# A change to a kernel

A Trainium2 kernel in Tile. Each change is traced through the code before it is run; then its result is given, and at the end why.

## The inputs

From the reference program:

~~~python
kernel_name = 'mk_seq_postln_d1_jaxref_r4_7253f3'
~~~

The reference program's inputs, by name, type and shape:

~~~text
L0_attn_x: float32 [8, 1024, 256]
L0_attn_Wq: float32 [256, 256]
L0_attn_bq: float32 [256]
L0_attn_Wk: float32 [256, 256]
L0_attn_bk: float32 [256]
L0_attn_Wv: float32 [256, 256]
L0_attn_bv: float32 [256]
L0_attn_Wo: float32 [256, 256]
L0_attn_bo: float32 [256]
L0_attn_ln_g: float32 [256]
L0_attn_ln_b: float32 [256]
L0_ffn_ln1_g: float32 [256]
L0_ffn_ln1_b: float32 [256]
L0_ffn_w1: float32 [1024, 256]
L0_ffn_b1: float32 [1024]
L0_ffn_ln2_g: float32 [1024]
L0_ffn_ln2_b: float32 [1024]
L0_ffn_w2: float32 [256, 1024]
L0_ffn_b2: float32 [256]
~~~

## The kernel

This version passes the check below.

~~~python
from contextlib import ExitStack
import concourse.bass as bass
import concourse.tile as tile
from concourse import mybir
from concourse.masks import make_identity
from concourse._compat import with_exitstack
F32 = mybir.dt.float32
I32 = mybir.dt.int32
F32R = mybir.dt.float32r
AF = mybir.ActivationFunctionType
ALU = mybir.AluOpType
AX = mybir.AxisListType
P = 128
EPS = 1e-5
XBUFS = 9
BANKS = {"tp": 1, "w": 3, "ph": 2, "pf": 2}
LAG = 6
RING = 10
ROUND = 12582912.0
@with_exitstack
def attn_ffn_postln_kernel(
    ctx: ExitStack,
    tc: tile.TileContext,
    x: bass.AP,
    wqkv: bass.AP,
    wo: bass.AP,
    w1: bass.AP,
    w2: bass.AP,
    rows: bass.AP,
    cols: bass.AP,
    out: bass.AP,
):
    nc = tc.nc
    B, N, C = x.shape
    HID = w1.shape[1]
    D = 16
    H = C // D
    KC = C // P
    HC = HID // P
    NT = N // P
    G = 4
    NB = NT // G
    TB = G * P
    const = ctx.enter_context(tc.tile_pool(name="const", bufs=1))
    xpool = ctx.enter_context(tc.tile_pool(name="xpool", bufs=XBUFS))
    small = ctx.enter_context(tc.tile_pool(name="small", bufs=4))
    big = ctx.enter_context(tc.tile_pool(name="big", bufs=1))
    ps = ctx.enter_context(tc.tile_pool(name="ps", bufs=2, space=bass.MemoryType.PSUM))
    wqkv_sb = const.tile([P, KC, 3 * C], F32, name="wqkv_sb")
    wo_sb = const.tile([P, KC, C], F32, name="wo_sb")
    t1 = const.tile([P, KC, HID], F32R, name="t1")
    t2 = const.tile([P, HC, C + 2], F32R, name="t2")
    rows_sb = const.tile([P, 3, C], F32, name="rows_sb")
    cols_sb = const.tile([P, cols.shape[1]], F32, name="cols_sb")
    blocks = [(b, g) for b in range(B) for g in range(NB)]
    xs = {}
    def of_block(dram, i):
        b, g = blocks[i]
        return dram[b].rearrange("(p t) c -> p t c", p=P)[:, g * G : (g + 1) * G, :]
    def load(i):
        if i < len(blocks):
            xs[i] = xpool.tile([P, G, C], F32, tag="x", name=f"x_{i}")
            nc.sync.dma_start(xs[i], of_block(x, i))
    w3 = wqkv.rearrange("(k p) o -> p k o", p=P)
    bkv = const.tile([P, 2 * KC], F32, name="bkv")
    b1 = const.tile([P, HC], F32, name="b1")
    load(0)
    nc.scalar.dma_start(wqkv_sb[:, :, C : 2 * C], w3[:, :, C : 2 * C])
    with nc.allow_non_contiguous_dma("vectors of 512 and 1024"):
        nc.gpsimd.dma_start(bkv, rows[C : 3 * C].rearrange("(i p) -> p i", p=P))
    nc.sync.dma_start(wqkv_sb[:, :, 0:C], w3[:, :, 0:C])
    nc.gpsimd.dma_start(rows_sb[:, 0, :], rows[0:C].partition_broadcast(P))
    load(1)
    nc.sync.dma_start(cols_sb, cols)
    nc.sync.dma_start(wo_sb, wo.rearrange("(k p) o -> p k o", p=P))
    nc.sync.dma_start(wqkv_sb[:, :, 2 * C :], w3[:, :, 2 * C :])
    load(2)
    nc.sync.dma_start(
        rows_sb[:, 1:3, :].rearrange("p a c -> p (a c)"),
        rows[3 * C : 5 * C].partition_broadcast(P),
    )
    with nc.allow_non_contiguous_dma("vectors of 512 and 1024"):
        nc.sync.dma_start(b1, rows[5 * C :].rearrange("(i p) -> p i", p=P))
    bq_b, bo_b, b2_b = rows_sb[:, 0, :], rows_sb[:, 1, :], rows_sb[:, 2, :]
    ln_g, ln_b = cols_sb[:, 0:2], cols_sb[:, 2:4]
    ln1_g, ln1_b = cols_sb[:, 4:6], cols_sb[:, 6:8]
    ln2_g, ln2_b = cols_sb[:, 8:16], cols_sb[:, 16:24]
    ident = const.tile([P, P], F32, name="ident")
    make_identity(nc, ident)
    ones = const.tile([P, P], F32, name="ones")
    nc.vector.memset(ones, 1.0)
    mhalf = const.tile([P, 2 * G], F32, name="mhalf")
    nc.vector.memset(mhalf, -0.5)
    pick = const.tile([2, 2, P], F32, name="pick")
    for i in range(2):
        nc.vector.tensor_scalar(pick[:, i, :], ones[:2, :], ident[:2, i : i + 1], None, ALU.mult)
    mask = const.tile([P, P], F32, name="mask")
    nc.gpsimd.memset(mask, 1.0)
    mask3 = mask.rearrange("p (h d) -> p h d", d=D)
    nc.gpsimd.affine_select(
        out=mask3, in_=mask3, compare_op=ALU.is_ge, fill=0.0, base=0,
        pattern=[[-D, P // D], [0, D]], channel_multiplier=1,
    )
    nc.gpsimd.affine_select(
        out=mask3, in_=mask3, compare_op=ALU.is_ge, fill=0.0, base=D - 1,
        pattern=[[D, P // D], [0, D]], channel_multiplier=-1,
    )
    def finish_all(steps):
        while True:
            try:
                next(steps)
            except StopIteration as end:
                return end.value
    def power(v, name):
        n = v.shape[1]
        y = small.tile([P, 2 * G], F32, tag="ny", name=f"ny_{name}")[:, :n]
        t = small.tile([P, 2 * G], F32, tag="nt", name=f"nt_{name}")[:, :n]
        nc.gpsimd.tensor_tensor(y, v, mhalf[:, :n], ALU.pow)
        yield LAG
        nc.vector.tensor_tensor(t, y, y, ALU.mult)
        yield
        nc.vector.scalar_tensor_tensor(t, t, -0.5, v, ALU.mult, ALU.mult)
        yield
        nc.vector.scalar_tensor_tensor(y, t, 1.5, y, ALU.add, ALU.mult)
        return y
    gs1 = const.tile([P, KC], F32, name="gs1")
    inv2 = const.tile([P, 1], F32, name="inv2")
    bh = const.tile([P, HC], F32, name="bh")
    shift = const.tile([P, 1], F32, name="shift")
    gm = const.tile([P, HC], F32, name="gm")
    g2sum = const.tile([P, C], F32, name="g2sum")
    bout = const.tile([P, C], F32, name="bout")
    w1s, w2s = (
        [big.tile([P, 2 * TB], F32, tag="u", bufs=RING, name=f"{name}_{i}") for i in range(2)]
        for name in ("w1", "w2")
    )
    for k in range(KC):
        nc.sync.dma_start(w1s[k], w1[k * P : (k + 1) * P, :])
    load(3)
    for k in range(2):
        nc.sync.dma_start(
            w2s[k].rearrange("p (j c) -> p j c", c=C),
            w2.rearrange("(j p) c -> p j c", p=P)[:, 4 * k : 4 * k + 4, :],
        )
    for i in range(4, XBUFS):
        load(i)
    def quantise(parts, t_sb, inv, name):
        part = small.tile([P, 2], F32, tag="part", name=f"part_{name}")
        for i, w in enumerate(parts):
            yield
            size = big.tile([P, 2 * TB], F32, tag="u", bufs=RING, name=f"size_{name}_{i}")
            nc.scalar.activation(size, w, AF.Abs, accum_out=part[:, i : i + 1])
        yield
        one = small.tile([P, 1], F32, tag="one", name=f"one_{name}")
        nc.vector.tensor_reduce(one, part, AX.X, ALU.add)
        yield
        total = ps.tile([P, TB], F32, tag="tp", bufs=1, name=f"total_{name}")
        nc.tensor.matmul(total[:, 0:1], ones, one, start=True, stop=True)
        mean = small.tile([P, 1], F32, tag="mean", name=f"mean_{name}")
        nc.vector.tensor_scalar(mean, total[:, 0:1], 1.0 / (C * HID), 1e-5, ALU.mult, ALU.max)
        scale = small.tile([P, 1], F32, tag="scale", name=f"scale_{name}")
        nc.vector.reciprocal(scale, mean)
        nc.vector.reciprocal(inv, scale)
        for i, w in enumerate(parts):
            yield
            nc.scalar.activation(w, w, AF.Copy, scale=scale)
            yield
            for c in range(0, 2 * TB, TB):
                piece = w[:, c : c + TB]
                nc.vector.tensor_scalar(piece, piece, 1.0, ROUND, ALU.min, ALU.add)
                nc.vector.tensor_scalar(t_sb(i, c), piece, -ROUND, -1.0, ALU.add, ALU.max)
                yield
    def rows_of(w, vecs, n, name):
        m = vecs(0).shape[1]
        pr = ps.tile([P, TB], F32, tag="tp", bufs=1, name=f"pr_{name}")
        for j in range(n):
            nc.tensor.matmul(pr[:m, :C], vecs(j), w(j), start=(j == 0), stop=(j == n - 1))
        row = big.tile([P, TB], F32, tag="u", bufs=RING, name=f"row_{name}")[:m, :C]
        nc.vector.tensor_copy(row, pr[:m, :C])
        yield
        pb = ps.tile([P, 2, C], F32, tag="tp", bufs=1, name=f"pb_{name}")
        for i in range(m):
            nc.tensor.matmul(
                pb[:, i, :], pick[:m, i, :], row, start=(i == 0), stop=(i == m - 1),
                skip_group_check=True,
            )
        return pb
    def prepare1():
        inv1 = const.tile([P, 1], F32, name="inv1")
        yield from quantise(w1s, lambda k, c: t1[:, k, c : c + TB], inv1, "w1")
        nc.vector.tensor_scalar(gs1, ln1_g, inv1, None, ALU.mult)
        yield
        pb = ps.tile([P, TB], F32, tag="tp", bufs=1, name="pb1")
        for j in range(HC):
            for k in range(KC):
                nc.tensor.matmul(
                    pb[:, j : j + 1], t1[:, k, j * P : (j + 1) * P].bitcast(F32),
                    ln1_b[:, k : k + 1], start=(j == 0 and k == 0),
                    stop=(j == HC - 1 and k == KC - 1), skip_group_check=True,
                )
        nc.vector.scalar_tensor_tensor(bh, pb[:, 0:HC], inv1, b1, ALU.mult, ALU.add)
    def prepare2():
        yield from quantise(w2s, lambda i, c: t2[:, 4 * i + c // C : 4 * i + c // C + 2, :C], inv2, "w2")
        yield
        gb = cols_sb[:, 8:24].rearrange("p (v j) -> p v j", v=2)
        pg = yield from rows_of(
            lambda j: t2[:, j, :C].bitcast(F32), lambda j: gb[:, :, j], HC, "2"
        )
        nc.vector.tensor_copy(g2sum, pg[:, 0, :])
        nc.vector.scalar_tensor_tensor(bout, pg[:, 1, :], inv2, b2_b, ALU.mult, ALU.add)
        yield
        power = const.tile([P, HC], F32, name="power")
        nc.vector.tensor_scalar(
            power.bitcast(I32), ln2_g.bitcast(I32), -0x800000, None, ALU.bitwise_and
        )
        nc.vector.tensor_scalar(
            gm.bitcast(I32), ln2_g.bitcast(I32), 0x7FFFFF, 0x3F800000,
            ALU.bitwise_and, ALU.bitwise_or,
        )
        inv = const.tile([P, HC], F32, name="inv_gm")
        nc.vector.reciprocal(inv, gm)
        nc.vector.tensor_copy(t2[:, :, C], inv)
        nc.vector.tensor_tensor(t2[:, :, C + 1], inv, t2[:, :, C].bitcast(F32), ALU.subtract)
        for j in range(HC):
            if j % 2 == 0:
                yield
            nc.vector.tensor_scalar(
                t2[:, j, :C], t2[:, j, :C].bitcast(F32), power[:, j : j + 1], None, ALU.mult
            )
    rs2_all = const.tile([P, B * NT], F32, name="rs2_all")
    wo_c = const.tile([P, KC, C], F32, name="wo_c")
    crow = const.tile([P, C], F32, name="crow")
    def prepare0():
        yield
        pc = yield from rows_of(
            lambda k: wo_sb[:, k, :], lambda k: ln_b[:, k : k + 1], KC, "0"
        )
        nc.vector.tensor_tensor(crow, pc[:, 0, :], bo_b, ALU.add)
        yield
        pm = ps.tile([P, TB], F32, tag="tp", bufs=1, name="ps_mean")
        for k in range(KC):
            nc.vector.tensor_scalar(
                wo_c[:, k, :], wo_sb[:, k, :], ln_g[:, k : k + 1], None, ALU.mult
            )
            nc.tensor.matmul(
                pm[:, 0:C], ones, wo_c[:, k, :], start=(k == 0), stop=(k == KC - 1)
            )
        for k in range(KC):
            nc.vector.scalar_tensor_tensor(
                wo_c[:, k, :], pm[:, 0:C], -1.0 / C, wo_c[:, k, :], ALU.mult, ALU.add
            )
    order = ctx.enter_context(tc.manual_schedule())
    xT, q, qT, ekT, ek, pa = {}, {}, {}, {}, {}, {}
    es, mb, z, mx, a0, aT, sT, sm = {}, {}, {}, {}, {}, {}, {}, {}
    ys, mvo = {}, {}
    def x_of(i):
        return xs[i]
    at = ["tp"]
    def bank(name):
        return ps.tile([P, TB], F32, tag=at[0], bufs=BANKS[at[0]], name=name)
    def turned(dst, src, k, name):
        pt = bank(name)
        for t in range(G):
            nc.tensor.transpose(pt[:, t * P : (t + 1) * P], src[:, t, k * P : (k + 1) * P], ident)
        nc.scalar.copy(dst, pt)
    def turn_x(i, k):
        if i >= len(blocks):
            return
        if k == 0:
            xT[i] = big.tile([P, KC, TB], F32, tag="xT", bufs=2, name=f"xT_{i}")
        turned(xT[i][:, k, :], x_of(i), k, f"ptx_{i}_{k}")
    def keys(i, c):
        b, g = blocks[i]
        if g == 0 and c == 0:
            mb[b] = small.tile([P, NB, KC], F32, tag="mb", name=f"mb_{b}")
            z[b] = small.tile([P, NB, KC], F32, tag="z", name=f"z_{b}")
        if c == 0:
            mx[i] = small.tile([P, KC], F32, tag="mx", name=f"mx_{i}")
            ekT[i] = []
        pk = ps.tile([P, TB], F32, tag="w", bufs=3, name=f"pk_{i}_{c}")
        for k in range(KC):
            nc.tensor.matmul(
                pk, wqkv_sb[:, k, C + c * P : C + (c + 1) * P], xT[i][:, k, :],
                start=(k == 0), stop=(k == KC - 1),
            )
        nc.vector.tensor_reduce(mx[i][:, c : c + 1], pk, AX.X, ALU.max)
        ekT[i].append(pk)
    def keys_bias(i):
        b, g = blocks[i]
        nb = small.tile([P, KC], F32, tag="nb", name=f"nb_{i}")
        nc.vector.tensor_tensor(mb[b][:, g, :], mx[i], bkv[:, 0:KC], ALU.add)
        more(1)
        nc.vector.tensor_tensor(nb, bkv[:, 0:KC], mb[b][:, g, :], ALU.subtract)
        mx[i] = nb
    def keys_exp(i):
        b, g = blocks[i]
        dst = big.tile([P, KC, TB], F32, tag="ekT", name=f"ekT_{i}")
        for c in range(KC):
            nc.scalar.activation(
                dst[:, c, :], ekT[i][c], AF.Exp, bias=mx[i][:, c : c + 1],
                accum_out=z[b][:, g, c : c + 1],
            )
        ekT[i] = dst
    def turn_keys(i, t):
        if t == 0:
            ek[i] = big.tile([P, G, C], F32, tag="ek", name=f"ek_{i}")
        pt = bank(f"pte_{i}_{t}")
        for n in range(2):
            for c in range(KC):
                nc.tensor.transpose(
                    pt[:, (n * KC + c) * P : (n * KC + c + 1) * P],
                    ekT[i][:, c, (t + n) * P : (t + n + 1) * P], ident,
                )
        nc.scalar.copy(ek[i][:, t : t + 2, :].rearrange("p t c -> p (t c)"), pt)
    def queries(i, t):
        if t == 0:
            q[i] = big.tile([P, G, C], F32, tag="q", bufs=2, name=f"q_{i}")
        pq = ps.tile([P, 2, C], F32, tag="w", bufs=3, name=f"pq_{i}_{t}")
        for n in range(2):
            for k in range(KC):
                nc.tensor.matmul(
                    pq[:, n, :], xT[i][:, k, (t + n) * P : (t + n + 1) * P],
                    wqkv_sb[:, k, 0:C], start=(k == 0), stop=(k == KC - 1),
                )
        nc.vector.tensor_tensor(
            q[i][:, t : t + 2, :], pq, bq_b.unsqueeze(1).to_broadcast([P, 2, C]), ALU.add
        )
    def heads(i):
        return q[i].rearrange("p t (h d) -> p (t h) d", d=D)
    def queries_max(i):
        qm = small.tile([P, G * H], F32, tag="qm", bufs=2, name=f"qm_{i}")
        nc.vector.tensor_reduce(qm, heads(i), AX.X, ALU.max)
        nc.gpsimd.tensor_tensor(
            heads(i), heads(i), qm.unsqueeze(2).to_broadcast([P, G * H, D]), ALU.subtract
        )
    def queries_exp(i):
        nc.scalar.activation(heads(i), heads(i), AF.Exp)
    def queries_sum(i):
        rq = small.tile([P, G * H], F32, tag="rq", bufs=2, name=f"rq_{i}")
        nc.vector.tensor_reduce(rq, heads(i), AX.X, ALU.add)
        more(1)
        nc.vector.reciprocal(rq, rq)
        nc.gpsimd.tensor_tensor(
            heads(i), heads(i), rq.unsqueeze(2).to_broadcast([P, G * H, D]), ALU.mult
        )
    def turn_queries(i, k):
        if not 0 <= i < len(blocks):
            return
        if k == 0:
            qT[i] = big.tile([P, KC, TB], F32, tag="qT", bufs=2, name=f"qT_{i}")
        turned(qT[i][:, k, :], q[i], k, f"ptq_{i}_{k}")
    def keys_x(i, c):
        if c == 0:
            pa[i] = ps.tile([P, KC, C], F32, tag="w", bufs=3, name=f"pa_{i}")
        for t in range(G):
            nc.tensor.matmul(
                pa[i][:, c, :], ek[i][:, t, c * P : (c + 1) * P], x_of(i)[:, t, :],
                start=(t == 0), stop=(t == G - 1),
            )
    def blocks_sum(b):
        m = small.tile([P, KC], F32, tag="m", name=f"m_{b}")
        nc.vector.tensor_tensor(m, mb[b][:, 0, :], mb[b][:, 1, :], ALU.max)
        e = small.tile([P, NB, KC], F32, tag="e", name=f"e_{b}")
        more(1)
        nc.vector.tensor_tensor(
            e, mb[b], m.unsqueeze(1).to_broadcast([P, NB, KC]), ALU.subtract
        )
        nc.scalar.activation(e, e, AF.Exp)
        es[b] = e, m
    def blocks_weights(b):
        e, m = es[b]
        nc.vector.tensor_tensor(z[b], z[b], e, ALU.mult)
        more(1)
        nc.vector.tensor_tensor(m, z[b][:, 0, :], z[b][:, 1, :], ALU.add)
        more(1)
        nc.vector.reciprocal(m, m)
        more(1)
        nc.vector.tensor_tensor(e, e, m.unsqueeze(1).to_broadcast([P, NB, KC]), ALU.mult)
    def first_block(b):
        e, _ = es[b]
        for c in range(KC):
            nc.scalar.activation(
                a0[b][:, c, :], a0[b][:, c, :], AF.Copy, scale=e[:, 0, c : c + 1]
            )
    def second_block(b):
        e, _ = es[b]
        for c in range(KC):
            nc.vector.scalar_tensor_tensor(
                a0[b][:, c, :], pa[2 * b + 1][:, c, :], e[:, 1, c : c + 1], a0[b][:, c, :],
                ALU.mult, ALU.add,
            )
    def state_turn(b):
        pt = bank(f"pta_{b}")
        for k in range(KC):
            for c in range(KC):
                nc.tensor.transpose(
                    pt[:, (k * KC + c) * P : (k * KC + c + 1) * P],
                    a0[b][:, c, k * P : (k + 1) * P], ident,
                )
        aT[b] = big.tile([P, KC, C], F32, tag="aT", name=f"aT_{b}")
        nc.scalar.copy(aT[b].rearrange("p k c -> p (k c)"), pt)
    def state_values(b):
        pst = bank(f"pst_{b}")
        sT[b] = big.tile([P, KC, P], F32, tag="sT", name=f"sT_{b}")
        for c in range(KC):
            for k in range(KC):
                nc.tensor.matmul(
                    pst[:, c * P : (c + 1) * P],
                    wqkv_sb[:, k, 2 * C + c * P : 2 * C + (c + 1) * P],
                    aT[b][:, k, c * P : (c + 1) * P], start=(k == 0), stop=(k == KC - 1),
                )
        for c in range(KC):
            nc.vector.scalar_tensor_tensor(
                sT[b][:, c, :], pst[:, c * P : (c + 1) * P], bkv[:, KC + c : KC + c + 1],
                mask, ALU.add, ALU.mult,
            )
    def state_out(b, c):
        if c == 0:
            sm[b] = big.tile([P, KC, P + C], F32, tag="sm", name=f"sm_{b}")
        pm = bank(f"psm_{b}_{c}")
        s0, m0 = (0, P) if c == 0 else (C, 0)
        nc.tensor.transpose(pm[:, s0 : s0 + P], sT[b][:, c, :], ident)
        nc.tensor.matmul(
            pm[:, m0 : m0 + C], sT[b][:, c, :], wo_c[:, c, :], start=True, stop=True
        )
        nc.scalar.copy(sm[b][:, c, :], pm[:, 0 : P + C])
    def attend(i, t):
        if not 0 <= i < len(blocks):
            return
        b, g = blocks[i]
        if t == 0:
            mvo[i] = small.tile([P, G, 2], F32, tag="mvo", name=f"mvo_{i}")
            ys[i] = big.tile([P, G, C], F32, tag="y", bufs=3, name=f"y_{i}")
        po = bank(f"po_{i}_{t}")
        for c in range(KC):
            nc.tensor.matmul(
                po[:, c * P : c * P + P + C], qT[i][:, c, t * P : (t + 1) * P],
                sm[b][:, c, :], start=(c == 0), stop=(c == KC - 1), skip_group_check=True,
            )
        o = big.tile([P, KC, P], F32, tag="o", bufs=4, name=f"o_{i}_{t}")
        nc.scalar.copy(o, po.rearrange("p (i c) -> p i c", c=P)[:, 0:4:3, :])
        nc.scalar.copy(ys[i][:, t, :], po[:, P : P + C])
        st = small.tile([P, 6], F32, tag="sto", name=f"sto_{i}_{t}")
        def rest():
            nc.vector.bn_stats(st, o.rearrange("p i c -> p (i c)"))
            yield
            nc.vector.bn_aggr(mvo[i][:, t, :], st)
        soon.append([rest(), 0])
    def norm(i):
        v = small.tile([P, 2 * NT], F32, tag="nv", name=f"nvo_{i}")[:, :G]
        nc.vector.tensor_scalar(v, mvo[i][:, :, 1], EPS, None, ALU.add)
        rs = yield from power(v, f"o_{i}")
        yield
        mv = small.tile([P, G, 2], F32, tag="mvy", name=f"mvy_{i}")
        for t in range(G):
            x_t = x_of(i)[:, t, :]
            nc.vector.scalar_tensor_tensor(
                x_t, ys[i][:, t, :], rs[:, t : t + 1], x_t, ALU.mult, ALU.add
            )
            yield
            st = small.tile([P, 6], F32, tag="st", name=f"st_y_{i}_{t}")
            nc.vector.bn_stats(st, x_t)
            yield
            nc.vector.bn_aggr(mv[:, t, :], st)
            yield
        v = small.tile([P, 2 * NT], F32, tag="nv", name=f"nvy_{i}")[:, : 2 * G]
        nc.vector.tensor_scalar(v[:, :G], mv[:, :, 1], EPS, None, ALU.add)
        yield
        nc.vector.tensor_scalar(v[:, G:], mv[:, :, 1], 1.0 + EPS, EPS * EPS, ALU.mult, ALU.add)
        rs = yield from power(v, f"y_{i}")
        yield
        sh = small.tile([P, G], F32, tag="shy", name=f"shy_{i}")
        nc.vector.scalar_tensor_tensor(sh, mv[:, :, 0], -1.0, rs[:, :G], ALU.mult, ALU.mult)
        rs2 = rs2_all[:, i * G : (i + 1) * G]
        yield
        nc.vector.tensor_tensor(rs2, rs[:, G:], rs[:, :G], ALU.mult)
        yield
        nc.vector.tensor_tensor(rs2, rs2, v[:, :G], ALU.mult)
        for t in range(G):
            applies.append((x_of(i)[:, t, :], sh[:, t : t + 1], rs[:, t : t + 1]))
    h0, hT, ph, u, sq, sqs, sums, sn, pf, mv, rs, sc, ms, zs = ({} for _ in range(14))
    def enter(i):
        h0[i] = big.tile([P, G, C], F32, tag="h0", name=f"h0_{i}")
        rs2 = rs2_all[:, i * G : (i + 1) * G]
        nc.gpsimd.tensor_tensor(
            h0[i], x_of(i), rs2.unsqueeze(2).to_broadcast([P, G, C]), ALU.mult
        )
        nc.gpsimd.dma_start(
            x_of(i), bout.unsqueeze(1).to_broadcast([P, G, C]), accum_op=ALU.add
        )
    def turn_input(i, k):
        if k == 0:
            tag = "xT" if i == len(blocks) - 2 else "hT"
            hT[i] = [
                big.tile([P, KC, TB], F32R, tag=tag, bufs=2, name=f"hT_{i}_{n}") for n in range(2)
            ]
        pt = bank(f"pth_{i}_{k}")
        for t in range(G):
            nc.tensor.transpose(
                pt[:, t * P : (t + 1) * P], h0[i][:, t, k * P : (k + 1) * P], ident
            )
        gain, (hi, lo) = gs1[:, k : k + 1], hT[i]
        nc.scalar.activation(hi[:, k, :], pt, AF.Copy, scale=gain)
        nc.vector.scalar_tensor_tensor(
            lo[:, k, :], pt, gain, hi[:, k, :].bitcast(F32), ALU.mult, ALU.subtract
        )
    held = small.tile([P, HC], F32, tag="held", bufs=1, name="held")
    def make_shift():
        one = small.tile([P, 1], F32, tag="one", name="one_shift")
        nc.scalar.activation(held, bh, AF.Gelu, accum_out=one)
        pk = ps.tile([P, TB], F32, tag="tp", bufs=1, name="pshift")
        nc.tensor.matmul(pk[:, 0:1], ones, one, start=True, stop=True)
        nc.vector.tensor_scalar(shift, pk[:, 0:1], -1.0 / HID, None, ALU.mult)
    def hidden(n):
        i, j = n // HC, n % HC
        ph[n] = ps.tile([P, TB], F32, tag="ph", bufs=2, name=f"ph_{n}")
        for s in range(2):
            for k in range(KC):
                nc.tensor.matmul(
                    ph[n], t1[:, k, j * P : (j + 1) * P], hT[i][s][:, k, :],
                    start=(s == 0 and k == 0), stop=(s == 1 and k == KC - 1),
                )
        nc.scalar.activation(ph[n], ph[n], AF.Gelu, bias=bh[:, j : j + 1])
        u[n] = big.tile([P, 2, TB], F32R, tag="u", bufs=RING, name=f"u_{n}")
        nc.scalar.activation(u[n][:, 0, :], ph[n], AF.Copy, scale=gm[:, j : j + 1])
        if n == 0:
            make_shift()
        if j == 0:
            sums[i] = big.tile([P, 2, TB], F32, tag="sums", bufs=2, name=f"sums_{i}")
        if j % 2 == 0:
            sq[i] = sums[i] if j == 0 else big.tile(
                [P, 2, TB], F32, tag="sq", bufs=2, name=f"sq_{n}"
            )
        sqs[n] = sq[i][:, j % 2, :]
        nc.scalar.activation(sqs[n], ph[n], AF.Square, bias=shift)
    def lower(n):
        i, j = n // HC, n % HC
        nc.vector.scalar_tensor_tensor(
            u[n][:, 1, :], ph[n], gm[:, j : j + 1], u[n][:, 0, :].bitcast(F32),
            ALU.mult, ALU.subtract,
        )
        if i < len(blocks) - 2:
            if j % 2 == 1 and j > 1:
                nc.gpsimd.dma_start(sums[i], sq[i], accum_op=ALU.add)
        elif j > 0:
            add_squares(n - 1)
            if j == HC - 1:
                add_squares(n)
    def add_squares(n):
        i, j = n // HC, n % HC
        if j > 0:
            nc.vector.tensor_tensor(sums[i][:, 0, :], sums[i][:, 0, :], sqs[n], ALU.add)
    def sum_halves(i):
        if i >= len(blocks) - 2:
            return
        nc.gpsimd.dma_start(sums[i][:, 0, :], sums[i][:, 1, :], accum_op=ALU.add)
    def sum_squares(i):
        pq = bank(f"psq_{i}").rearrange("p (t c) -> p t c", t=G)
        for t in range(G):
            nc.tensor.transpose(pq[:, t, :], sums[i][:, 0, t * P : (t + 1) * P], ident)
        sn[i] = small.tile([P, G], F32, tag="sn", name=f"sn_{i}")
        nc.vector.tensor_reduce(sn[i], pq, AX.X, ALU.add)
    def product(n, m):
        i, j = n // HC, n % HC
        if j == 0:
            tag = "w" if m == 1 and i > len(blocks) - 4 else "pf"
            pf[i, m] = [
                ps.tile([P, TB], F32, tag=tag, bufs=BANKS[tag], name=f"pf_{i}_{2 * m + t}")[:, : C + 2]
                for t in range(2)
            ]
        for t in range(2):
            for s in range(2):
                nc.tensor.matmul(
                    pf[i, m][t], u[n][:, s, (2 * m + t) * P : (2 * m + t + 1) * P], t2[:, j, :],
                    start=(j == 0 and s == 0), stop=(j == HC - 1 and s == 1),
                )
        if j == HC - 1:
            if m == 0:
                while behind:
                    more(1)
                zs[i] = big.tile([P, G, C + 2], F32, tag="z", name=f"z_{i}")
            for t in range(2):
                nc.scalar.copy(zs[i][:, 2 * m + t, :], pf[i, m][t])
            if i == len(blocks) - 1:
                (later if m else behind).append([rest(i, (2 * m, 2 * m + 2)), 0])
    def scales(i, tiles):
        lo, hi = tiles
        n = G if lo == 0 and i > 0 else 0
        v = small.tile([P, 2 * G], F32, tag="nv", name=f"nv_f_{i}_{lo}")[:, : n + hi - lo]
        if n:
            nc.vector.tensor_scalar(v[:, :n], mv[i - 1][:, :, 1], EPS, None, ALU.add)
            yield
        total = small.tile([P, G], F32, tag="total", name=f"total_{i}_{lo}")[:, : hi - lo]
        nc.vector.tensor_reduce(total, zs[i][:, lo:hi, C : C + 2], AX.X, ALU.add)
        yield
        dev = small.tile([P, G], F32, tag="dev", name=f"dev_{i}_{lo}")[:, : hi - lo]
        nc.vector.tensor_scalar(dev, total, 1.0 / HID, shift, ALU.mult, ALU.add)
        yield
        nc.vector.scalar_tensor_tensor(dev, dev, -1.0, dev, ALU.mult, ALU.mult)
        yield
        nc.vector.scalar_tensor_tensor(
            v[:, n:], sn[i][:, lo:hi], 1.0 / HID, dev, ALU.mult, ALU.add
        )
        yield
        nc.vector.tensor_scalar(v[:, n:], v[:, n:], EPS, EPS, ALU.add, ALU.max)
        r = yield from power(v, f"f_{i}_{lo}")
        if n:
            rs[i - 1] = r[:, :n]
        yield
        if lo == 0:
            sc[i] = small.tile([P, G], F32, tag="sc", name=f"sc_{i}")
            ms[i] = small.tile([P, G], F32, tag="ms", name=f"ms_{i}")
        nc.vector.tensor_scalar(sc[i][:, lo:hi], r[:, n:], inv2, None, ALU.mult)
        yield
        nc.vector.scalar_tensor_tensor(
            ms[i][:, lo:hi], total, -1.0 / HID, sc[i][:, lo:hi], ALU.mult, ALU.mult
        )
    def rest(i, tiles):
        lo, hi = tiles
        yield from scales(i, tiles)
        if lo == 0:
            if i > 0:
                finish(i - 1, rs[i - 1])
            mv[i] = small.tile([P, G, 2], F32, tag="mvf", name=f"mvf_{i}")
        for t in range(lo, hi):
            x_t = x_of(i)[:, t, :]
            yield
            nc.vector.scalar_tensor_tensor(
                x_t, zs[i][:, t, :C], sc[i][:, t : t + 1], x_t, ALU.mult, ALU.add
            )
            yield
            nc.vector.scalar_tensor_tensor(x_t, g2sum, ms[i][:, t : t + 1], x_t, ALU.mult, ALU.add)
        for t in range(lo, hi):
            st = small.tile([P, 6], F32, tag="st", name=f"st_f_{i}_{t}")
            yield
            nc.vector.bn_stats(st, x_of(i)[:, t, :])
            yield
            nc.vector.bn_aggr(mv[i][:, t, :], st)
        if i == len(blocks) - 1:
            yield
            v = small.tile([P, 2 * G], F32, tag="nv", name=f"nv_last_{lo}")[:, : hi - lo]
            nc.vector.tensor_scalar(v, mv[i][:, lo:hi, 1], EPS, None, ALU.add)
            r = yield from power(v, f"last_{lo}")
            sh = small.tile([P, G], F32, tag="sh", name=f"sh_{i}_{lo}")[:, : hi - lo]
            nc.vector.scalar_tensor_tensor(sh, mv[i][:, lo:hi, 0], -1.0, r, ALU.mult, ALU.mult)
            for t in range(lo, hi):
                x_t = x_of(i)[:, t, :]
                nc.scalar.activation(
                    x_t, x_t, AF.Identity, bias=sh[:, t - lo : t - lo + 1],
                    scale=r[:, t - lo : t - lo + 1],
                )
            nc.sync.dma_start(of_block(out, i)[:, lo:hi, :], x_of(i)[:, lo:hi, :])
    def finish(i, rs):
        sh = small.tile([P, G], F32, tag="sh", name=f"sh_{i}")
        nc.vector.scalar_tensor_tensor(sh, mv[i][:, :, 0], -1.0, rs, ALU.mult, ALU.mult)
        for t in range(G):
            x_t = x_of(i)[:, t, :]
            nc.gpsimd.tensor_scalar(
                x_t, x_t, rs[:, t : t + 1], sh[:, t : t + 1], ALU.mult, ALU.add
            )
        nc.sync.dma_start(of_block(out, i), x_of(i))
        load(i + XBUFS)
    def preparations():
        yield from prepare0()
        yield from prepare1()
        yield from prepare2()
    prep, applies = preparations(), []
    soon, behind, later = [], [], []
    low = []
    def more(n):
        for _ in range(n):
            done = False
            for queue in (soon, behind, later):
                while queue and not done:
                    steps, wait = queue[0]
                    if wait > 0:
                        break
                    wait = next(steps, soon)
                    if wait is soon:
                        queue.pop(0)
                        continue
                    queue[0][1] = wait or 0
                    done = True
                if done:
                    break
            passed()
    def passed():
        for queue in (soon, behind, later):
            if queue:
                queue[0][1] -= 1
    def apply(n):
        for _ in range(n):
            if applies:
                x_t, sh, rs = applies.pop(0)
                nc.scalar.activation(x_t, x_t, AF.Identity, bias=sh, scale=rs)
    ORDER = {
        "early": """
            q0 m q2 qm m k0 m st0 k1 kb m st1/w m p m st2 tq0 st3/w m p m ke bs tx0 m a/w m
            tq1/ph a/w p m tx1/ph a/w m te0 qe en m te2/ph m x0 m qs bw p a/w m ti0/tp m x1 cr m
            ti1/ph m
        """,
        "mid": """
            H q0 m H q2 qm m H A k0 m st0 sq/w H A k1 kb m H A st1/w m p H A m st2 H A tq0 st3/w
            m p H A m ke bs tx0 m a/w A m tq1/ph a/w p A m tx1/ph a/w m te0 qe en B m B te2/ph m
            B x0 m qs bw p B a/w m B ti0/tp B m x1 cr m B ti1/ph B m sh
        """,
        "16": """
            H m H m H A m st0 sq/w H A m H A st1/w m p H A m st2 H A tq0 st3/w m p H A m m a/w
            a/w A m tq1/ph a/w a/w p A m a/w a/w m en B m B m B m p B a/w a/w m B ti0/tp B m m B
            ti1/ph B m sh
        """,
        "17": """
            m4 H m4 H sq m4 H A B m4 H A B m4 H A B m4 H A B p en m4 H A B p m4 H A B p m4 A B m4
            A B sh ti0 m4 ti1 m4
        """,
        "18": """
            m4 H m4 H sq m4 H A B m4 H A B m4 H A B m4 H A B p en m4 H A B p m4 H A B p m4 A B m4
            A B sh ti0 m4 ti1 m4
        """,
        "19": """
            m4 H m4 H sq m4 H A B m4 H A B m4 H A B m4 H A B p en m4 H A B p m4 H A sh sq/w B p m4 A B m4 A B ti0 m4 ti1 m4
        """,
        "20": """
            m8 m8
        """,
    }
    count = dict.fromkeys(("H", "A", "B", "sh", "sq", "a", "tq", "en", "ti"), 0)
    def turn(what, n, parts=1):
        k = count[what]
        count[what] += k < n * parts
        return (k // parts, k % parts) if k < n * parts else None
    def piece(what, i):
        NBL, CHUNKS = len(blocks), len(blocks) * HC
        real = i < NBL
        b, g = i // NB, i % NB
        state = g == 0 and 0 < b <= B
        if what == "H":
            one = turn("H", CHUNKS)
            if one:
                assert count["ti"] >= (one[0] // HC + 1) * KC
                hidden(one[0])
                if low:
                    lower(low.pop())
                low.append(one[0])
        elif low:
            lower(low.pop())
        if what in ("A", "B"):
            one = turn(what, CHUNKS)
            if one:
                product(one[0], "AB".index(what))
        elif what[0] == "m":
            more(int(what[1:] or 4))
            next(prep, None)
        elif what == "p":
            apply(1)
        elif what in ("q0", "q2") and real:
            queries(i, int(what[1]))
        elif what == "qm" and real:
            queries_max(i)
        elif what == "qe" and real:
            queries_exp(i)
        elif what == "qs" and real:
            queries_sum(i)
        elif what in ("k0", "k1") and real:
            keys(i, int(what[1]))
        elif what == "kb" and real:
            keys_bias(i)
        elif what == "ke" and real:
            keys_exp(i)
        elif what == "bs" and real and g == 1:
            blocks_sum(b)
        elif what == "bw" and real and g == 1:
            blocks_weights(b)
        elif what in ("te0", "te2") and real:
            turn_keys(i, int(what[2]))
        elif what in ("x0", "x1") and real:
            keys_x(i, int(what[1]))
        elif what == "cr" and real:
            if g == 0:
                a0[b] = big.tile([P, KC, C], F32, tag="a0", bufs=2, name=f"a0_{b}")
                nc.scalar.copy(a0[b], pa[i])
            else:
                first_block(b)
                second_block(b)
            nc.gpsimd.dma_start(
                x_of(i), crow.unsqueeze(1).to_broadcast([P, G, C]), accum_op=ALU.add
            )
        elif what in ("tx0", "tx1"):
            turn_x(i + 1, int(what[2]))
        elif what[:2] == "tq" and i > 0:
            one = turn("tq", NBL, KC)
            if one:
                turn_queries(*one)
        elif what == "st0" and state:
            state_turn(b - 1)
        elif what == "st1" and state:
            state_values(b - 1)
        elif what in ("st2", "st3") and state:
            state_out(b - 1, int(what[2]) - 2)
        elif what == "a" and i > 1:
            one = turn("a", NBL, G)
            if one:
                assert count["tq"] >= (one[0] + 1) * KC
                attend(*one)
                if one[1] == G - 1:
                    later.append([norm(one[0]), 0])
        elif what == "en" and i > 2:
            one = turn("en", NBL)
            if one:
                while later and len(applies) < G:
                    more(1)
                apply(G)
                enter(one[0])
        elif what[:2] == "ti" and i > 2:
            one = turn("ti", NBL, KC)
            if one:
                n = one[0]
                assert count["en"] > n and count["H"] >= (n if n < NBL - 2 else n - 1) * HC
                turn_input(*one)
        elif what == "sh" and i > 3:
            one = turn("sh", NBL)
            if one:
                assert count["H"] - len(low) >= (one[0] + 1) * HC
                sum_halves(one[0])
        elif what == "sq" and i > 4:
            one = turn("sq", NBL)
            if one:
                n = one[0]
                assert count["sh"] > n
                sum_squares(n)
                if n < NBL - 1:
                    assert count["B"] >= (n + 1) * HC
                    behind.append([rest(n, (0, G)), 0])
    turn_x(0, 0)
    turn_x(0, 1)
    last = len(blocks)
    for i in range(last + 5):
        names = {last + k: str(16 + k) for k in range(5)}
        for what in ORDER[names.get(i, "early" if i < 4 else "mid")].split():
            what, _, tag = what.partition("/")
            at[0] = tag or "tp"
            piece(what, i)
        if i == 3:
            for _ in prep:
                pass
    assert all(n == len(blocks) * {"H": HC, "A": HC, "B": HC, "a": G, "tq": KC, "ti": KC}.get(w, 1)
               for w, n in count.items()), count
    while soon or behind or later:
        more(1)
_OUT_SHAPE = (8, 1024, 256)
def kernel(**inputs):
    import numpy as _np
    import concourse.bacc as _bacc
    import concourse.tile as _tile
    from concourse import mybir as _mybir
    from concourse.bass_utils import run_bass_kernel_spmd as _run
    a = {name: _np.asarray(v) for name, v in inputs.items()}
    at = {name[len("L0_attn_"):]: v for name, v in a.items() if name.startswith("L0_attn_")}
    ff = {name[len("L0_ffn_"):]: v for name, v in a.items() if name.startswith("L0_ffn_")}
    laid = {
        "x": at["x"],
        "wqkv": _np.concatenate([at["Wq"].T, at["Wk"].T, at["Wv"].T], axis=1),
        "wo": at["Wo"].T,
        "w1": ff["w1"].T,
        "w2": ff["w2"].T,
        "rows": _np.concatenate([at["bq"], at["bk"], at["bv"], at["bo"], ff["b2"], ff["b1"]]),
        "cols": _np.concatenate(
            [at["ln_g"], at["ln_b"], ff["ln1_g"], ff["ln1_b"], ff["ln2_g"], ff["ln2_b"]]
        ).reshape(-1, 128).T,
    }
    nc = _bacc.Bacc("TRN2", target_bir_lowering=False, num_devices=1)
    arrays, args = {}, []
    for name, v in laid.items():
        v = _np.ascontiguousarray(v)
        arrays[f"in_{name}_dram"] = v
        args.append(nc.dram_tensor(f"in_{name}_dram", v.shape, _mybir.dt.from_np(v.dtype), kind="ExternalInput").ap())
    args.append(nc.dram_tensor("out_0_dram", _OUT_SHAPE, _mybir.dt.float32, kind="ExternalOutput").ap())
    with _tile.TileContext(nc) as tc:
        attn_ffn_postln_kernel(tc, *args)
    r = _run(nc, [arrays], core_ids=[0])
    return r.results[0]["out_0_dram"]
~~~

## The check

Each version is built for the chip and then run in the instruction-level simulator with its race detector on. The run must end, and the outputs must be finite and agree with the reference within bounds. A version can fail by a data race, a semaphore race, a deadlock, NaN or inf, wrong values, a read of memory that it has not written, or a refusal by the build. The simulator fills memory that was never written with NaN and refuses most reads of bytes that still belong to an earlier tile. Tile gives a tile its slot at its first write; tiles of one tag take their slots in the order in which the code first writes them, while other ready work may be reordered; a deadlock over slots is found when the kernel is built.

## Change 1, to the kernel above

~~~diff
--- before.py
+++ after.py
@@ -1,3 +1,4 @@
+import itertools
 from contextlib import ExitStack
 import concourse.bass as bass
 import concourse.tile as tile
@@ -13,7 +14,7 @@
 P = 128
 EPS = 1e-5
 XBUFS = 9
-BANKS = {"tp": 1, "w": 3, "ph": 2, "pf": 2}
+BANKS = {"tp": 1, "ph": 2, "pf": 2}
 LAG = 6
 RING = 10
 ROUND = 12582912.0
@@ -256,8 +257,13 @@
     def x_of(i):
         return xs[i]
     at = ["tp"]
+    applies, normed = [], set()
+    turn_of_w = itertools.cycle(("w0", "w1", "w2"))
+    def bank_of(shape, name):
+        tag = next(turn_of_w) if at[0] == "w" else at[0]
+        return ps.tile(shape, F32, tag=tag, bufs=BANKS.get(tag, 1), name=name)
     def bank(name):
-        return ps.tile([P, TB], F32, tag=at[0], bufs=BANKS[at[0]], name=name)
+        return bank_of([P, TB], name)
     def turned(dst, src, k, name):
         pt = bank(name)
         for t in range(G):
@@ -277,7 +283,7 @@
         if c == 0:
             mx[i] = small.tile([P, KC], F32, tag="mx", name=f"mx_{i}")
             ekT[i] = []
-        pk = ps.tile([P, TB], F32, tag="w", bufs=3, name=f"pk_{i}_{c}")
+        pk = bank_of([P, TB], f"pk_{i}_{c}")
         for k in range(KC):
             nc.tensor.matmul(
                 pk, wqkv_sb[:, k, C + c * P : C + (c + 1) * P], xT[i][:, k, :],
@@ -315,7 +321,7 @@
     def queries(i, t):
         if t == 0:
             q[i] = big.tile([P, G, C], F32, tag="q", bufs=2, name=f"q_{i}")
-        pq = ps.tile([P, 2, C], F32, tag="w", bufs=3, name=f"pq_{i}_{t}")
+        pq = bank_of([P, 2, C], f"pq_{i}_{t}")
         for n in range(2):
             for k in range(KC):
                 nc.tensor.matmul(
@@ -351,7 +357,7 @@
         turned(qT[i][:, k, :], q[i], k, f"ptq_{i}_{k}")
     def keys_x(i, c):
         if c == 0:
-            pa[i] = ps.tile([P, KC, C], F32, tag="w", bufs=3, name=f"pa_{i}")
+            pa[i] = bank_of([P, KC, C], f"pa_{i}")
         for t in range(G):
             nc.tensor.matmul(
                 pa[i][:, c, :], ek[i][:, t, c * P : (c + 1) * P], x_of(i)[:, t, :],
@@ -477,7 +483,8 @@
         yield
         nc.vector.tensor_tensor(rs2, rs2, v[:, :G], ALU.mult)
         for t in range(G):
-            applies.append((x_of(i)[:, t, :], sh[:, t : t + 1], rs[:, t : t + 1]))
+            applies.append((i, x_of(i)[:, t, :], sh[:, t : t + 1], rs[:, t : t + 1]))
+        normed.add(i)
     h0, hT, ph, u, sq, sqs, sums, sn, pf, mv, rs, sc, ms, zs = ({} for _ in range(14))
     def enter(i):
         h0[i] = big.tile([P, G, C], F32, tag="h0", name=f"h0_{i}")
@@ -513,7 +520,8 @@
         nc.vector.tensor_scalar(shift, pk[:, 0:1], -1.0 / HID, None, ALU.mult)
     def hidden(n):
         i, j = n // HC, n % HC
-        ph[n] = ps.tile([P, TB], F32, tag="ph", bufs=2, name=f"ph_{n}")
+        at[0] = "w2" if i > len(blocks) - 4 and n % 3 == 2 else "ph"
+        ph[n] = bank(f"ph_{n}")
         for s in range(2):
             for k in range(KC):
                 nc.tensor.matmul(
@@ -539,7 +547,7 @@
             u[n][:, 1, :], ph[n], gm[:, j : j + 1], u[n][:, 0, :].bitcast(F32),
             ALU.mult, ALU.subtract,
         )
-        if i < len(blocks) - 2:
+        if i < len(blocks) - 1:
             if j % 2 == 1 and j > 1:
                 nc.gpsimd.dma_start(sums[i], sq[i], accum_op=ALU.add)
         elif j > 0:
@@ -549,9 +557,10 @@
     def add_squares(n):
         i, j = n // HC, n % HC
         if j > 0:
-            nc.vector.tensor_tensor(sums[i][:, 0, :], sums[i][:, 0, :], sqs[n], ALU.add)
+            engine = nc.gpsimd if j < HC - 2 else nc.vector
+            engine.tensor_tensor(sums[i][:, 0, :], sums[i][:, 0, :], sqs[n], ALU.add)
     def sum_halves(i):
-        if i >= len(blocks) - 2:
+        if i == len(blocks) - 1:
             return
         nc.gpsimd.dma_start(sums[i][:, 0, :], sums[i][:, 1, :], accum_op=ALU.add)
     def sum_squares(i):
@@ -563,11 +572,10 @@
     def product(n, m):
         i, j = n // HC, n % HC
         if j == 0:
-            tag = "w" if m == 1 and i > len(blocks) - 4 else "pf"
-            pf[i, m] = [
-                ps.tile([P, TB], F32, tag=tag, bufs=BANKS[tag], name=f"pf_{i}_{2 * m + t}")[:, : C + 2]
-                for t in range(2)
-            ]
+            pf[i, m] = []
+            for t in range(2):
+                at[0] = f"w{t}" if m == 1 and i > len(blocks) - 4 else "pf"
+                pf[i, m].append(bank(f"pf_{i}_{2 * m + t}")[:, : C + 2])
         for t in range(2):
             for s in range(2):
                 nc.tensor.matmul(
@@ -664,7 +672,7 @@
         yield from prepare0()
         yield from prepare1()
         yield from prepare2()
-    prep, applies = preparations(), []
+    prep = preparations()
     soon, behind, later = [], [], []
     low = []
     def more(n):
@@ -691,7 +699,7 @@
     def apply(n):
         for _ in range(n):
             if applies:
-                x_t, sh, rs = applies.pop(0)
+                _, x_t, sh, rs = applies.pop(0)
                 nc.scalar.activation(x_t, x_t, AF.Identity, bias=sh, scale=rs)
     ORDER = {
         "early": """
@@ -718,7 +726,7 @@
             A B sh ti0 m4 ti1 m4
         """,
         "19": """
-            m4 H m4 H sq m4 H A B m4 H A B m4 H A B m4 H A B p en m4 H A B p m4 H A sh sq/w B p m4 A B m4 A B ti0 m4 ti1 m4
+            m4 H m4 H sq m4 H A B m4 H A B m4 H A B m4 H A B p en m4 H A B p m4 H A sh sq/tp B p m4 A B m4 A B ti0 m4 ti1 m4
         """,
         "20": """
             m8 m8
@@ -807,9 +815,10 @@
         elif what == "en" and i > 2:
             one = turn("en", NBL)
             if one:
-                while later and len(applies) < G:
+                while one[0] not in normed:
                     more(1)
-                apply(G)
+                while any(a[0] <= one[0] for a in applies):
+                    apply(1)
                 enter(one[0])
         elif what[:2] == "ti" and i > 2:
             one = turn("ti", NBL, KC)
@@ -838,7 +847,7 @@
         names = {last + k: str(16 + k) for k in range(5)}
         for what in ORDER[names.get(i, "early" if i < 4 else "mid")].split():
             what, _, tag = what.partition("/")
-            at[0] = tag or "tp"
+            at[0] = tag or ("w" if what in ("q0", "q2", "k0", "k1", "x0") else "tp")
             piece(what, i)
         if i == 3:
             for _ in prep:
~~~

### Trace

1. The hunks in order.
- `import itertools` is added, and `BANKS` loses `"w": 3`.
- `applies` moves up and `normed` is added. `turn_of_w` cycles w0, w1, w2, and `bank_of` gives each of those tags `bufs=1` through `BANKS.get(tag, 1)`.
- `keys` (`pk`), `queries` (`pq`) and `keys_x` (`pa`) take their tile through `bank_of`.
- `norm` puts the block number into `applies` and adds it to `normed`.
- `hidden` uses w2 for every third chunk of blocks 13 to 15.
- `lower`, `add_squares` and `sum_halves`: block 14 moves to the accumulating DMA, and block 15 adds on GpSimd for j < 6.
- `product` uses w0 and w1 for m == 1 in blocks 13 to 15.
- `apply` unpacks four fields, `sq/w` in "19" becomes `sq/tp`, `en` waits on `normed`, and the loop's default tag is "w" for q0, q2, k0, k1 and x0.

2. PSUM space. Before: tp 1 + w 3 + ph 2 + pf 2 = 8 banks. After: tp 1 + w0 1 + w1 1 + w2 1 + ph 2 + pf 2 = 8. Every tile is 512 fp32 columns or fewer, one 2 KiB bank. The total fits.

3. Does a stale `at[0]` leak from `hidden` or `product` into another bank? `at[0]` is set again before each `piece`. `lower`, `more` and `prep` call no `bank`; the preparations and `make_shift` name "tp" themselves. The first `turn_x(0, 0)` sees "tp". Closed.

4. GpSimd operands in `add_squares`: `sums[i][:, 0, :]` and `sqs[n]` are both tiles of `big`, in SBUF. The Trainium skill's PSUM page bars GpSimd from PSUM only, so the operands are legal. For j = 6 and 7 the add is on VectorE over the same bytes, and Tile orders that by the tile accesses.

5. Block 14 now uses pair sums: `sq` at j = 0 is `sums` itself, and at j = 3, 5 and 7 the DMA adds `sq` to `sums`. `sh` then adds half 1 to half 0. Both halves were written by Square at j = 0 and 1. `add_squares` runs for block 15 alone, where half 1 is not needed because j = 1 is added from `sqs`. The values agree.

6. `en`: `while one[0] not in normed: more(1)` ends once `norm(n)` has run out, provided it was queued. `en` of block n follows the attends of block n by at least one round. `any(a[0] <= one[0] ...)` pops from the front, and the entries are in block order. It ends.

7. The `w` rotation. C = 256, so KC = 2; N = 1024, so NB = 2 and there are 16 blocks. Takes of the cycle at i = 0, "early": q0 w0, q2 w1, k0 w2, k1 w0. `st1` and `st3` need `state`, false at b = 0; `a` needs i > 1; x0 takes w1. Five takes, so the next is w2.

8. i = 1: q0 w2, q2 w0, k0 w1, k1 w2, x0 w0. At x0, w0 last held `pq_1_2`, read by its VectorE add long before. At i = 0, x0 on w1 follows `pq_0_2` likewise. The next take is w1.

9. i = 2, with b = 1 and g = 0, so `state` is true: q0 w1, q2 w2, k0 w0 (`pk_2_0`), k1 w1 (`pk_2_1`), st1/w w2 (`pst_0`), st3/w w0 (`psm_0_1`). Is `pk_2_0` free at st3? Its readers are `nc.vector.tensor_reduce(mx[i][:, c : c + 1], pk, ...)` in `keys` and `nc.scalar.activation(dst[:, c, :], ekT[i][c], AF.Exp, ...)` in `keys_exp`. The string reads `st1/w m p m st2 tq0 st3/w m p m ke`, so the Exp is written after st3.

10. How did the old code stand here? With tag "w" and `bufs=3`, `pk_2_0` and `pk_2_1` held two slots and `pst_0` the third. `pst_0` is fully read by the `sT` VectorE ops before st2's transpose of `sT`. `psm_0_1` could take that freed third slot. Tile's allocation from a free pool fits this. Now the name w0 forces the one slot that `pk_2_0` still holds.

11. Does the wait close a cycle? `psm_0_1`'s first write is `nc.tensor.transpose(pm[:, s0 : s0 + P], sT[b][:, c, :], ident)`, which needs w0 released, hence the Exp of `pk_2_0`. On ScalarE, `nc.scalar.copy(sm[b][:, c, :], pm[:, 0 : P + C])` of st3 is written before that Exp and reads `psm_0_1`. The Trainium skill's PSUM page states that ScalarE's queue is strict FIFO. So copy waits for transpose, transpose waits for Exp, and Exp stands behind copy.

12. Could a reordering lift the Exp ahead? The Exp itself depends only on `mx` and `pk`, so a scheduler free to pick ready work could do so. These lines run under `tc.manual_schedule()`, and the whole ORDER table is built to fix the issue order. On that reading the written order stands. What `manual_schedule` does internally is not printed, which leaves some doubt.

13. Mid rounds repeat it sooner. At an even i such as 6 the takes are k0 X, sq/w X+1, k1 X+2, and st1/w back to X, again before `ke`. At odd i `state` is false: pk0 X, sq X+1, pk1 X+2, then `ke` frees both before `a/w`, so that closes. In those rounds pa takes one slot and a single `a/w` follows before `cr`, so pa closes as well.

14. The tail: `pf_{i}_2` and `pf_{i}_3` hold w0 and w1 over a block, and every third `ph` uses w2. In "19", `sq/tp` avoids the cycle. These places come after the finding and do not change it.

15. Weighing: space, operands and sums hold. The first fault met is at i = 2, where st3 asks for w0 while `pk_2_0` still waits for an Exp behind st3's own copy. Under the written order this is certain, and slot deadlocks are found at the build. The forecast is a deadlock, with the remaining chance resting on a scheduler that would lift the Exp.

Verdict before the run: it deadlocks (chance of passing: 24 in 100).

### Result

The version deadlocked.

~~~text
DeadlockException: Deadlock detected!
Tile psm_0_1_500 (needed by I-501, InstMatmult from kernel.py::428) is waiting for a slot of tag 'w0' of pool 'ps' (bufs=1); all of that tag's slots are held by pk_2_0_462.
If the tiles on a line above must be live at the same time, raise bufs= for their tag or give some of them another tag.
  line 887, in kernel: with _tile.TileContext(nc) as tc:
~~~

## Trying a fix

Steps 9 and 11 found it: psm_0_1_500, needed by I-501, asks for w0, held by pk_2_0_462, with bufs=1. Step 13's even rounds repeat it. The repair lets any free bank of the three serve, with the tail's extra users drawing on them.

~~~diff
--- before.py
+++ after.py
@@ -15,5 +15,5 @@
 EPS = 1e-5
 XBUFS = 9
-BANKS = {"tp": 1, "ph": 2, "pf": 2}
+BANKS = {"tp": 1, "w": 3, "ph": 2, "pf": 2}
 LAG = 6
 RING = 10
@@ -259,8 +259,6 @@
     at = ["tp"]
     applies, normed = [], set()
-    turn_of_w = itertools.cycle(("w0", "w1", "w2"))
     def bank_of(shape, name):
-        tag = next(turn_of_w) if at[0] == "w" else at[0]
-        return ps.tile(shape, F32, tag=tag, bufs=BANKS.get(tag, 1), name=name)
+        return ps.tile(shape, F32, tag=at[0], bufs=BANKS[at[0]], name=name)
     def bank(name):
         return bank_of([P, TB], name)
@@ -521,5 +519,5 @@
     def hidden(n):
         i, j = n // HC, n % HC
-        at[0] = "w2" if i > len(blocks) - 4 and n % 3 == 2 else "ph"
+        at[0] = "w" if i > len(blocks) - 4 and n % 3 == 2 else "ph"
         ph[n] = bank(f"ph_{n}")
         for s in range(2):
@@ -575,5 +573,5 @@
             pf[i, m] = []
             for t in range(2):
-                at[0] = f"w{t}" if m == 1 and i > len(blocks) - 4 else "pf"
+                at[0] = "w" if m == 1 and i > len(blocks) - 4 else "pf"
                 pf[i, m].append(bank(f"pf_{i}_{2 * m + t}")[:, : C + 2])
         for t in range(2):
~~~

In the early and mid rounds the w tiles return to the passing kernel's order over three slots, so psm_0_1 takes the slot that pst_0 frees. PSUM stays at 1 + 3 + 2 + 2 = 8 banks. From round 17 two pf tiles and one ph tile fill w, and each ph is lowered before the next third chunk. The remaining risk is the never-run part: GpSimd adds, block 14's DMA sums and the new `en` loop. Chance of passing: 87 in 100.

The patched version passed the check.

The run confirms the cause and that the patched version passes the whole check, though not on a chip. It cures the fault: a free bank of `w` serves whichever tile comes next. Given up is the fixed turn of w0, w1 and w2; the third bank for `hidden` and the two for `product` stay in use. `import itertools` is left unused. The GpSimd adds, block 14's DMA sums and the `en` loop passed only together.

## Why change 1 failed

The rule comes from the message and the code: a tile waits for a slot of its own tag, even while a bank under another tag is free. Three interchangeable banks had become three named slots given out in a fixed turn. Before the change, `"w": 3` protected these lines: `psm_0_1` could take the slot that `pst_0` had left, while both key tiles still waited for their Exp.

On a chip. The build stops while the instructions are being ordered, so no program exists and nothing reaches a chip.

The trace in hindsight. The trace reached the real cause; steps 7 to 11 decided it, and their counts hold.

Step 12 rested partly on a reading of `manual_schedule`, whose internals are not printed; the result settles that the Exp was not lifted ahead. Step 13 named a second meeting in mid rounds with even i, where `sq/w` brings `st1/w` back to the slot of k0; that holds from i = 6 on, since `sq` needs i > 4 and round 4 repeats the pattern of round 2. The build stopped earlier, so this was never reached. The patched version does not have it, since `psq` is read at once by its reduce and its slot of `w` can be reused. Step 14 left the tail tags largely unexamined. Step 5 says that block 15 does not need half 1; in fact `sqs[n]` at j = 1 is half 1 of `sums`, and the add reads it. Only the separate sum of the two halves is not needed there, so the step's result on the values stands.

To carry over. When a tag with several slots is split into single-slot tags given out in a fixed turn, count the takes and check that no reader of a tile's previous holder stands behind work that waits for the new tile. Having that last reader written before the new tile's first write is the plain way to be sure, above all where a manual schedule fixes the order.
